# A change to a kernel

A Trainium2 kernel in raw Bass. Each change is traced through the code before it is run; then its result is given, and at the end why.

## The inputs

From the reference program:

~~~python
kernel_name = 'mk_metaformer_d1_conv_nchw256_r2_0886f8'
~~~

The reference program's inputs, by name, type and shape:

~~~text
x: float32 [16, 128, 32, 32]
L0_conv_w_qkv: float32 [768, 128]
L0_conv_w_out: float32 [128, 256]
L0_conv_b_out: float32 [128]
L0_ffn_Wr: float32 [128, 8]
L0_ffn_br: float32 [8]
L0_ffn_W1: float32 [8, 128, 128]
L0_ffn_b1: float32 [8, 128]
L0_ffn_g1: float32 [8, 128]
L0_ffn_be1: float32 [8, 128]
L0_ffn_m1: float32 [8, 128]
L0_ffn_v1: float32 [8, 128]
L0_ffn_W2: float32 [8, 128, 128]
L0_ffn_b2: float32 [8, 128]
L0_ffn_g2: float32 [8, 128]
L0_ffn_be2: float32 [8, 128]
L0_ffn_m2: float32 [8, 128]
L0_ffn_v2: float32 [8, 128]
L0_ffn_Wo: float32 [8, 128, 128]
L0_ffn_bo: float32 [8, 128]
~~~

## The kernel

This version passes the check below. Parts that the changes do not touch are left out, as marked.

~~~python
from contextlib import ExitStack
import numpy as np
import concourse.bass as bass
from concourse import mybir
F32 = mybir.dt.float32
F32R = mybir.dt.float32r
ALU = mybir.AluOpType
ACT = mybir.ActivationFunctionType
AX = mybir.AxisListType
IMAGES, C, SIDE = 16, 128, 32
PIXELS = SIDE * SIDE
CHUNKS = PIXELS // 128
HEADS, HEAD_DIM = 8, 32
LATENT = HEADS * HEAD_DIM
EXPERTS, HIDDEN = 8, 128
BANK = 512
LN_C_EPS, LN_T_EPS, BN_EPS = 1e-6, 1e-5, 1e-3
G1, V1, B1, M1, BE1, G2, V2, B2, M2, BE2 = range(10)
S1, T1, S2 = range(3)
MINUS_HALF, BN_EPS_K, ONE_C, MINUS_ONE = range(4)
CONSTANTS = {MINUS_HALF: -0.5, BN_EPS_K: BN_EPS, ONE_C: 1.0 / C, MINUS_ONE: -1.0}
TWO_MEAN, DIFFERENCE, SQUARES, BETWEEN, MINUS_MEAN, WITHIN, VARIANCE, RSTD, SHIFT = range(9)
def wait(engine, semaphore, count):
    if not isinstance(count, int) or count > 0:
        engine.wait_ge(semaphore, count)
def at(t, n):
    return isinstance(t, int) and t == n
def metaformer_kernel(nc, x, w_qkv, w_out, b_out, Wr, br, W1, W2, Wo, small, bo, ident_in, heads_in, out):
# ... lines 29 to 37 left out
    with ExitStack() as ctx:
        def sb(name, shape, dt=F32):
            return ctx.enter_context(nc.sbuf_tensor(name, shape, dt))
        def sem(name):
            return ctx.enter_context(nc.semaphore(name))
# ... lines 43 to 47 left out
        ident = sb("ident", [128, 128])
        t2 = sb("t2", [HIDDEN, EXPERTS])
        minus_t2 = sb("minus_t2", [HIDDEN, EXPERTS])
        t2_diag = sb("t2_diag", [HIDDEN, EXPERTS, EXPERTS + 1])
# ... lines 52 to 68 left out
        small_sb = sb("small_sb", [HIDDEN, 10, EXPERTS])
        bn_std = sb("bn_std", [HIDDEN, 2, EXPERTS])
        bn_tmp = sb("bn_tmp", [HIDDEN, 2, EXPERTS])
        cols = sb("cols", [HIDDEN, 3, EXPERTS])
        minus_mean = sb("minus_mean", [128, 128])
        xT = sb("xT", [128, CHUNKS, C])
        x1T = sb("x1T", [128, CHUNKS, C])
        ln_wait = sb("ln_wait", [128, CHUNKS])
        const = sb("const", [128, len(CONSTANTS), CHUNKS])
        x_in = [route_all[:, p] for p in (6, 7)]
        x_res = [sb(f"x_res{p}", [C, PIXELS]) for p in range(2)]
        xnT = [as_tokens(n) for n in (4, 5)]
        sb("spacer", [128, 48])
        xn_hi = [sb(f"xn_hi{p}", [C, PIXELS], F32R) for p in range(2)]
        xn_lo = [sb(f"xn_lo{p}", [C, PIXELS], F32R) for p in range(2)]
# ... lines 84 to 94 left out
        xn2T = sb("xn2T", [128, CHUNKS, C])
        xn2 = [sb(f"xn2_{p}", [C, PIXELS]) for p in range(2)]
        st = [sb(f"st{k}", [128, CHUNKS, 6]) for k in range(2)]
        ln = [sb(f"ln{k}", [128, 9, CHUNKS]) for k in range(2)]
        p_tok, p_chan, p_k, p_e, p_g = banks(0, 2), banks(2, 2), banks(4, 2), banks(6, 1), banks(7, 1)
# ... lines 100 to 105 stand in the diff
        res_loaded = [sem(f"res_loaded{p}") for p in range(2)]
        x1_stored = [sem(f"x1_stored{p}") for p in range(2)]
        xn2_stored = [sem(f"xn2_stored{p}") for p in range(2)]
        const_set = sem("const_set")
        wT_done, wk_hi_done, wT_moved = sem("wT_done"), sem("wk_hi_done"), sem("wT_moved")
        bn_step, cols_done, bcast_done, scaled = sem("bn_step"), sem("cols_done"), sem("bcast_done"), sem("scaled")
        shift_done, w1_shifted, w_hi_done, w_split = sem("shift_done"), sem("w1_shifted"), sem("w_hi_done"), sem("w_split")
        k_done, ctx_done, tx_done, y_done = sem("k_done"), sem("ctx_done"), sem("tx_done"), sem("y_done")
        m_done, mx_done, e_done, g_done = sem("m_done"), sem("mx_done"), sem("e_done"), sem("g_done")
        xnt_done, x1t_done, xn2t_done = sem("xnt_done"), sem("x1t_done"), sem("xn2t_done")
        xn2_moved, exp_done, m_hi_done = sem("xn2_moved"), sem("exp_done"), sem("m_hi_done")
        e_moved, xn_hi_done = sem("e_moved"), sem("xn_hi_done")
        copy1_done, copy2_done = sem("copy1_done"), sem("copy2_done")
        g_moved, max_done, negmax_done, ctx_moved = sem("g_moved"), sem("max_done"), sem("negmax_done"), sem("ctx_moved")
        rsum_done, y_moved, stats1_done, m_lo_done = sem("rsum_done"), sem("y_moved"), sem("stats1_done"), sem("m_lo_done")
        x1_done, xn_lo_done, stats2_done, norm2_first = sem("x1_done"), sem("xn_lo_done"), sem("stats2_done"), sem("norm2_first")
        norm1_first = sem("norm1_first")
        stats_done = [stats1_done, stats2_done]
# ... lines 124 to 128 left out
        norm1_done, norm2_last, feat_done = sem("norm1_done"), sem("norm2_last"), sem("feat_done")
# ... lines 130 to 140 left out
        def norm1_split(image):
            return 5 if at(image, 0) else 0
# ... lines 143 to 165 left out
        h2_lo = [sb(f"h2_lo{p}", [HIDDEN, PIXELS], F32R) for p in range(2)] + xn_lo
# ... lines 167 to 178 left out
        t2_ready, wo_t2_done, bo_full_done = sem("t2_ready"), sem("wo_t2_done"), sem("bo_full_done")
# ... lines 180 to 182 left out
        def slots(engine, slot, begin=BRIDGED):
            period = 2 * EXPERTS
            first = L3_LAG + EXPERTS
            for s in range(begin, first):
                slot(s, s, s // EXPERTS)
            trips = (SLOTS - first) // period
            with engine.Fori(0, trips) as i:
                for k in range(first, first + period):
                    slot(period * i + k, k % period, 2 * i + k // EXPERTS)
            for s in range(first + trips * period, SLOTS + L3_LAG):
                slot(s, s % period, s // EXPERTS)
        def exists(s):
            return not isinstance(s, int) or 0 <= s < SLOTS
# ... lines 196 to 204 stand in the diff
            sp.dma_start(bout_sb[:], b_out).then_inc(attn_w, 16)
            sp.dma_start(x_in[1], x[1]).then_inc(in_loaded[1], 16)
            sp.dma_start(bo_sb[:], bo).then_inc(expert_w, 16)
            sp.dma_start(wr_sb[:], Wr).then_inc(expert_w, 16)
            sp.dma_start(br_sb[:], br).then_inc(expert_w, 16)
            for k, w in enumerate((W1, W2, Wo)):
                sp.dma_start(w_raw[:, k], w.rearrange("e c h -> c e h")).then_inc(expert_w, 16)
            def step(t, p, s, a, b, c, f, d):
                q = 1 - p
                if not isinstance(t, int) or -1 <= t < IMAGES - 3:
                    sp.wait_ge(tx_done, t + 2)
                    sp.dma_start(x_in[q], x[t + 3]).then_inc(in_loaded[q], 16)
                if at(t, IMAGES - 3):
# ... lines 218 to 241 left out
            for e in range(SPREAD, EXPERTS):
                sp.dma_start(route_all[:, e, :], route_dram[e:e + 1, :].to_broadcast([128, PIXELS])).then_inc(route_loaded[e], 16)
# ... lines 244 to 262 left out
            for n in range(2):
                sp.wait_ge(last_done, n + 1)
                px = slice(BANK * n, BANK * (n + 1))
# ... lines 266 to 269 left out
        def _(pe):
            pe.wait_ge(ident_loaded, 16)
            def step(t, p, s, a, b, c, f, d):
                q = 1 - p
                if b:
# ... lines 275 to 281 stand in the diff
                        half = slice(128 * j, 128 * (j + 1))
                        mm = pe.matmul(p_g[:, 256 + 128 * j:256 + 128 * (j + 1)], wvT[:, half], gT[:, half], start=True, stop=True)
                    mm.then_inc(ctx_done, 1)
# ... lines 285 to 291 stand in the diff
                    for j in range(2):
                        mm = pe.matmul(p_g[:, 128 * j:128 * (j + 1)], ctxT[:, j, :], woutT[:, j, :], start=True, stop=True)
# ... lines 294 to 300 stand in the diff
                    turn(p_k, lambda n: x_in[p][:, 128 * n:128 * (n + 1)]).then_inc(tx_done, 1)
                if c:
                    pe.wait_ge(y_moved, t)
                    for j in range(2):
                        mm = pe.matmul(p_g[:, 256:384], wqkv_sb[:, j, :], y_sb[:, j, :], start=j == 0, stop=j == 1)
                    mm.then_inc(m_done, 1)
                if at(t, -2):
                    pe.wait_ge(attn_w, 4 * 16)
                    for k in range(4):
                        pe.transpose(p_chan[:, 128 * k:128 * (k + 1)], wqkv_sb[:, 2 + k, :], ident[:])
                    for j in range(2):
                        mm = pe.transpose(p_chan[:, BANK + 128 * j:BANK + 128 * (j + 1)],
                                          wout_sb[:, 128 * j:128 * (j + 1)], ident[:])
                    mm.then_inc(wT_done, 1)
# ... lines 315 to 350 stand in the diff
                    add_g(t, p, 0, 1)
                    turn_e(t, 1, 1)
                    add_g(t, p, 1, 0)
                    add_g(t, p, 1, 1)
            def add_m(q):
                for n in range(2):
                    px = slice(BANK * n, BANK * (n + 1))
                    pe.matmul(p_chan[:, px], mT_hi[:], xn_hi[q][:, px], start=True, stop=False)
                    pe.matmul(p_chan[:, px], mT_hi[:], xn_lo[q][:, px], start=False, stop=False)
                    mm = pe.matmul(p_chan[:, px], mT_lo[:], xn_hi[q][:, px], start=False, stop=True)
                mm.then_inc(mx_done, 1)
            def turn_xn2(image, dst):
                pe.wait_ge(norm2_first, image + 1)
# ... lines 364 to 375 stand in the diff
                                   start=False, stop=True)
                mm.then_inc(shift_done, 1)
            def shifts_through_wo():
                pe.wait_ge(t2_ready, 1)
                for e in range(EXPERTS):
                    mm = pe.matmul(p_g[0:EXPERTS, 256:384], t2_diag[:].rearrange("p e f -> p (e f)")[:, 8 * e:8 * (e + 1)],
                                   w_raw[:, 2, e, :], start=e == 0, stop=e == EXPERTS - 1)
# ... lines 383 to 402 stand in the diff
                    mm.then_inc(k_done, 1)
            def turn_e(t, j, h):
                if h == 0:
                    pe.wait_ge(exp_done, 2 * t + j + 1)
                wait(pe, e_moved, 4 * t + 2 * j + h)
                for n in range(4):
                    chunk = 4 * h + n
                    mm = pe.transpose(p_e[:, 128 * n:128 * (n + 1)], ek[j][:, 128 * chunk:128 * (chunk + 1)], ident[:])
                mm.then_inc(e_done, 1)
            def add_g(t, p, j, h):
# ... lines 413 to 415 left out
                for n in range(4):
                    chunk = 4 * h + n
                    mm = pe.matmul(p_g[:, 128 * j:128 * (j + 1)], xnT[p][:, chunk, :], ekT[j][:, chunk, :],
                                   start=chunk == 0, stop=chunk == CHUNKS - 1)
                if (j, h) == (1, 1):
                    mm.then_inc(g_done, 1)
            def layer(dst, which, e, hi, lo, first, last):
                for w, part in ((w_hi, hi), (w_lo, hi), (w_hi, lo)):
                    for n in range(2):
                        px = slice(BANK * n, BANK * (n + 1))
                        mm = pe.matmul(dst[:, px], w[:, which, e, :], part[:, px],
                                       start=first and w is w_hi and part is hi, stop=last and part is lo, skip_group_check=True)
                return mm
            def half_layer1(dst, s, n):
                px = slice(BANK * n, BANK * (n + 1))
                for w, part in ((w_hi, xs_hi[0]), (w_lo, xs_hi[0]), (w_hi, xs_lo[0])):
                    mm = pe.matmul(dst[:, px], w[:, 0, s, :], part[:, px], start=w is w_hi and part is xs_hi[0],
                                   stop=part is xs_lo[0], skip_group_check=True)
                return mm
            def layer1_into(dst, s):
                layer(dst, 0, s, xs_hi[0], xs_lo[0], True, True).then_inc(l1_done, 1)
            def layer1(s, k, image):
# ... lines 438 to 440 left out
                wait(pe, h1_lo_done, s - 1)
                layer(z1[k % 2], 0, e, xs_hi[p], xs_lo[p], True, True).then_inc(l1_done, 1)
            def layer2(s, k):
                pe.wait_ge(h1_lo_done, s + 1)
                if isinstance(s, int) and s <= EARLY:
                    wait(pe, z2_moved, s)
# ... lines 447 to 467 left out
            turn(p_tok, lambda n: x_res[0][:, 128 * n:128 * (n + 1)]).then_inc(x1t_done, 1)
# ... lines 469 to 484 left out
            half_layer1(p_k, 1, 1).then_inc(l1_done, 1)
# ... lines 486 to 491 left out
            turn(p_late, lambda n: x_res[1][:, 128 * n:128 * (n + 1)]).then_inc(x1t_done, 1)
# ... lines 493 to 498 left out
            turn(p_chan, lambda n: feat[:, n, :]).then_inc(turned, 1)
# ... lines 500 to 514 left out
            turn_part(p_chan, EXPERTS, lambda n: route[:, n, :]).then_inc(routeT_done, 1)
            turn(p_late, lambda n: route[:, n, 0:1].to_broadcast([128, 128])).then_inc(spread, 1)
            pe.wait_ge(h1_lo_done, 5)
            turn(p_k, lambda n: route[:, n, 1:2].to_broadcast([128, 128])).then_inc(spread, 1)
# ... lines 519 to 540 left out
        def _(act):
            def expert_weights_high(k):
                nc.scalar.copy(w_hi[:, k].rearrange("p e h -> p (e h)"),
                               w_raw[:, k].rearrange("p e h -> p (e h)")).then_inc(w_hi_done, 1)
            def step(t, p, s, a, b, c, f, d):
                q = 1 - p
                if c:
                    act.wait_ge(g_done, t)
                    wait(act, ctx_done, t - 1)
                    nc.scalar.copy(gT[:], p_g[:, 0:LATENT]).then_inc(g_moved, 1)
                if b:
                    exp_half(t, p, 0)
                    exp_half(t, p, 1)
                    move_e(t, 0, 0)
                if f:
                    act.wait_ge(x1t_done, t - 1)
                    wait(act, norm2_first, t - 2)
                    wait(act, norm2_last, t - 2)
                    nc.scalar.copy(x1T[:], p_chan).then_inc(copy2_done, 1)
                if c:
# ... lines 561 to 580 stand in the diff
                for r in range(2):
                    if at(t, IMAGES - 2 + r):
                        if r:
# ... lines 584 to 590 stand in the diff
                    move_e(t, 1, 1)
                if f and not at(t, IMAGES - 1):
                    act.wait_ge(ln_done[1], t - 1)
                    wait(act, xn2t_done, t - 2)
                    wait(act, feat_done, t - 2)
                    for n in range(norm2_split(t - 2)):
                        ins = nc.scalar.activation(xn2T[:, n, :], x1T[:, n, :], ACT.Identity,
# ... lines 598 to 609 stand in the diff
                    act.wait_ge(xn2_stored[q], 8 * image - 8 * q)
                nc.scalar.activation(xn2[q][:], src, ACT.Copy, bias=1.0).then_inc(xn2_moved, 1)
            def move_e(t, j, h):
                act.wait_ge(e_done, 4 * t + 2 * j + h + 1)
                wait(act, g_done, t)
                nc.scalar.copy(ekT[j][:, 4 * h:4 * h + 4, :].rearrange("p n d -> p (n d)"), p_e).then_inc(e_moved, 1)
            def exp_half(t, p, j):
                act.wait_ge(negmax_done, 2 * t + j + 1)
                wait(act, e_done, 4 * t + 2 * j - 2)
                if j == 0:
                    wait(act, rsum_done, t - 1)
                nc.scalar.activation(ek[j], k_out[j], ACT.Exp, bias=negmax[:, j:j + 1],
                                     accum_out=sums[p][:, j:j + 1]).then_inc(exp_done, 1)
            def h1_high(s, k, src=None):
                r = k % 2
                act.wait_ge(l1_done, s + 1)
                wait(act, l2_done, s - 1)
                nc.scalar.activation(h1_hi[r][:], z1[r] if src is None else src, ACT.Relu).then_inc(h1_hi_done, 1)
            def z2_out(s):
                act.wait_ge(l2_done, s + 1)
                nc.scalar.copy(z2_early[s], z2).then_inc(z2_moved, 1)
            def h2_high(s, k):
                r = k % RING
                act.wait_ge(h2w_done, s + 1)
                wait(act, l3_done, s - RING + 1)
                nc.scalar.copy(h2_hi[r][:], h2w[r]).then_inc(h2_hi_done, 1)
# ... lines 636 to 638 left out
            nc.scalar.copy(gT[:], p_g[:, 0:LATENT]).then_inc(g_moved, 1)
# ... lines 640 to 642 left out
            nc.scalar.copy(x1T[:], p_tok).then_inc(copy2_done, 1)
# ... lines 644 to 646 left out
            nc.scalar.copy(mT_hi[:], p_g[:, 256:384]).then_inc(m_hi_done, 1)
# ... lines 648 to 650 left out
            act.wait_ge(norm1_done, IMAGES)
            nc.scalar.copy(xT[:], p_late).then_inc(copy2_done, 1)
# ... lines 653 to 656 left out
            nc.scalar.mul(feat_most[:], p_chan, 1.0 / IMAGES).then_inc(feat_most_moved, 1)
# ... lines 658 to 666 left out
            nc.scalar.copy(routeT[:], y[0:EXPERTS, :]).then_inc(routeT_moved, 1)
            act.wait_ge(spread, 1)
            nc.scalar.copy(route_all[:, 0, :], p_late).then_inc(spread_moved[0], 1)
            act.wait_ge(spread, 2)
            nc.scalar.copy(route_all[:, 1, :], p_k).then_inc(spread_moved[1], 1)
            h2_high(0, 0)
            act.wait_ge(bias_done, 1)
            nc.scalar.copy(bias_out, y).then_inc(bias_moved, 1)
# ... lines 675 to 678 left out
            def slot(s, k, image):
# ... lines 680 to 683 left out
                if k % EXPERTS == 4 and exists(s + EXPERTS):
                    p = 1 - k // EXPERTS
                    act.wait_ge(xs_loaded[p], 8 * image + (16 if p else 24))
                    wait(act, l1_done, s - 4)
                    nc.scalar.copy(xs_hi[p][:], xs_in[p][:]).then_inc(xs_hi_done, 1)
            slots(act, slot)
        @block.vector
        def _(dve):
            flat = [w_raw[:, k].rearrange("p e h -> p (e h)") for k in range(3)]
            def low_part(k, count):
                dve.wait_ge(w_hi_done, count)
                nc.vector.tensor_tensor(w_lo[:, k].rearrange("p e h -> p (e h)"), flat[k],
                                        w_hi[:, k].rearrange("p e h -> p (e h)").bitcast(F32), ALU.subtract).then_inc(w_split, 1)
            def step(t, p, s, a, b, c, f, d):
                q = 1 - p
# ... lines 699 to 715 stand in the diff
                    for j in range(2):
                        ins = nc.vector.tensor_tensor(ctxT[:, j, :], p_g[:, 256 + 128 * j:256 + 128 * (j + 1)], heads[:], ALU.mult)
                    ins.then_inc(ctx_moved, 1)
                    dve.wait_ge(exp_done, 2 * t)
                    nc.vector.reciprocal(rsum[:], sums[q][:]).then_inc(rsum_done, 1)
                    dve.wait_ge(rsum_done, t)
                    dve.wait_ge(y_done, t)
                    wait(dve, m_done, t - 1)
# ... lines 724 to 734 stand in the diff
                    nc.vector.tensor_tensor(mT_lo[:], p_g[:, 256:384], mT_hi[:].bitcast(F32), ALU.subtract).then_inc(m_lo_done, 1)
                if f:
                    halves(1, x1T, t - 2)
# ... lines 738 to 749 stand in the diff
                    dve.wait_ge(res_loaded[q], 8 * t + (0 if q else 8))
                    nc.vector.scalar_tensor_tensor(out=x_res[q][:], in0=p_chan, scalar=bout_sb[:, 0:1], in1=x_res[q][:],
                                                   op0=ALU.add, op1=ALU.add).then_inc(x1_done, 1)
                if at(t, IMAGES - 1):
                    h1_low(0, 0, p_tok)
                    norm2_part(IMAGES - 3, x1T)
# ... lines 756 to 769 stand in the diff
                dve.wait_ge((copy1_done, copy2_done)[k], image + 1)
                for n in range(first, last):
                    ins = nc.vector.bn_stats(st[k][:, n, :], tokens[:, n, :])
                return ins
            def norm2_part(image, tokens):
# ... lines 775 to 777 left out
                for n in range(norm2_split(image)):
                    ins = nc.vector.tensor_scalar(xn2T[:, n, :], tokens[:, n, :], ln[1][:, RSTD, n:n + 1],
                                                  ln[1][:, SHIFT, n:n + 1], ALU.mult, ALU.add)
                ins.then_inc(norm2_first, 1)
            def statistics(k, image, eps):
                h, o = st[k], ln[k]
                dve.wait_ge(stats_done[k], image + 1)
                wait(dve, ln_done[k], image)
                nc.vector.tensor_tensor(o[:, TWO_MEAN], h[:, :, 1], h[:, :, 4], ALU.add)
                nc.vector.tensor_tensor(o[:, DIFFERENCE], h[:, :, 1], h[:, :, 4], ALU.subtract)
                nc.vector.tensor_tensor(o[:, SQUARES], h[:, :, 2], h[:, :, 5], ALU.add).then_inc(sums_done[k], 1)
                dve.wait_ge(sums_done[k], image + 1)
                nc.vector.scalar_tensor_tensor(out=o[:, BETWEEN], in0=o[:, DIFFERENCE], scalar=0.25, in1=o[:, DIFFERENCE],
                                               op0=ALU.mult, op1=ALU.mult)
                nc.vector.tensor_scalar(o[:, MINUS_MEAN], o[:, TWO_MEAN], -0.5, None, ALU.mult)
                nc.vector.tensor_scalar(o[:, WITHIN], o[:, SQUARES], 1.0 / C, eps, ALU.mult, ALU.add).then_inc(terms_done[k], 1)
                dve.wait_ge(terms_done[k], image + 1)
                nc.vector.tensor_tensor(o[:, VARIANCE], o[:, WITHIN], o[:, BETWEEN], ALU.add).then_inc(var_done[k], 1)
            def head_max(t, j):
                for n in range(2):
                    dve.wait_ge(k_done, 4 * t + 2 * j + n + 1)
                    nc.vector.tensor_reduce(rawmax[:, j, n:n + 1], k_out[j][:, BANK * n:BANK * (n + 1)], AX.X, ALU.max).then_inc(max_done, 1)
                dve.wait_ge(max_done, 4 * t + 2 * j + 2)
                wait(dve, exp_done, 2 * t + j - 1)
                nc.vector.tensor_scalar(negmax[:, j:j + 1], rawmax[:, j, 0:1], rawmax[:, j, 1:2], -1.0,
                                        ALU.max, ALU.mult).then_inc(negmax_done, 1)
            def h1_low(s, k, src=None):
                r = k % 2
                dve.wait_ge(h1_hi_done, s + 1)
                nc.vector.scalar_tensor_tensor(out=h1_lo[r][:], in0=z1[r] if src is None else src, scalar=0.0, in1=h1_hi[r][:].bitcast(F32),
                                               op0=ALU.max, op1=ALU.subtract).then_inc(h1_lo_done, 1)
            def weigh(s, k):
# ... lines 810 to 818 left out
                wait(dve, h2_hi_done, s - RING + 1)
                wait(dve, h2_lo_done, s - RING + 1)
                nc.vector.scalar_tensor_tensor(out=h2w[k % RING], in0=z, scalar=minus_t2[:, e:e + 1], in1=route_all[:, e, :],
                                               op0=ALU.max, op1=ALU.mult).then_inc(h2w_done, 1)
            def finish(b, p):
                dve.wait_ge(l3_done, EXPERTS * (b + 1))
                dve.wait_ge(x1_biased, b + 1)
                nc.vector.tensor_tensor(x_res[p][:], y, x_res[p][:], ALU.add).then_inc(out_done, 1)
# ... lines 827 to 829 left out
            for j in range(2):
                ins = nc.vector.tensor_tensor(ctxT[:, j, :], p_g[:, 256 + 128 * j:256 + 128 * (j + 1)], heads[:], ALU.mult)
            ins.then_inc(ctx_moved, 1)
            dve.wait_ge(exp_done, 2 * IMAGES)
# ... lines 834 to 838 left out
            for j in range(2):
                ins = nc.vector.tensor_scalar(y_sb[:, j, :], p_g[:, 128 * j:128 * (j + 1)], rsum[:, j:j + 1], None, ALU.mult)
            ins.then_inc(y_moved, 1)
            halves_part(1, x1T, IMAGES - 2, 3, CHUNKS).then_inc(stats_done[1], 1)
            dve.wait_ge(m_hi_done, IMAGES)
            nc.vector.tensor_tensor(mT_lo[:], p_g[:, 256:384], mT_hi[:].bitcast(F32), ALU.subtract).then_inc(m_lo_done, 1)
# ... lines 845 to 847 left out
            nc.vector.scalar_tensor_tensor(out=x_res[1][:], in0=p_chan, scalar=bout_sb[:, 0:1], in1=x_res[1][:],
                                           op0=ALU.add, op1=ALU.add).then_inc(x1_done, 1)
# ... lines 850 to 858 left out
            nc.vector.scalar_tensor_tensor(out=featT, in0=p_chan, scalar=1.0 / IMAGES, in1=feat_most[:],
                                           op0=ALU.mult, op1=ALU.add).then_inc(feat_moved, 1)
            dve.wait_ge(logits_done, 1)
            nc.vector.tensor_tensor(logits[:], p_late[:, 0:CHUNKS * EXPERTS].rearrange("p (n e) -> p n e", e=EXPERTS),
                                    br_sb[:].unsqueeze(1).to_broadcast([128, CHUNKS, EXPERTS]), ALU.add).then_inc(step_done, 1)
# ... lines 864 to 866 left out
            nc.vector.tensor_tensor(shifted[:], logits[:], top[:].unsqueeze(2).to_broadcast([128, CHUNKS, EXPERTS]),
                                    ALU.subtract).then_inc(step_done, 1)
            dve.wait_ge(grown_done, 1)
            nc.vector.tensor_reduce(total[:], grown[:], AX.X, ALU.add).then_inc(step_done, 1)
# ... lines 871 to 873 left out
            nc.vector.tensor_tensor(route[:], grown[:], share[:].unsqueeze(2).to_broadcast([128, CHUNKS, EXPERTS]),
                                    ALU.mult).then_inc(route_done, 1)
# ... lines 876 to 891 left out
            for n in range(2):
                dve.wait_ge(l3_done, SLOTS + n)
                px = slice(BANK * n, BANK * (n + 1))
                nc.vector.tensor_tensor(x_res[1][:, px], y[:, px], x_res[1][:, px], ALU.add).then_inc(last_done, 1)
        @block.gpsimd
        def _(pool):
            nc.gpsimd.memset(minus_mean[:], -1.0 / 128).then_inc(const_set, 1)
            nc.gpsimd.memset(feat[:], 0.0).then_inc(const_set, 1)
            nc.gpsimd.memset(t2_diag[:], 0.0).then_inc(const_set, 1)
            for k, value in CONSTANTS.items():
                nc.gpsimd.memset(const[:, k], value).then_inc(const_set, 1)
            pool.wait_ge(const_set, 3 + len(CONSTANTS))
            steps = [0]
            def bn(ins):
                steps[0] += 1
# ... lines 907 to 926 stand in the diff
                nc.gpsimd.tensor_tensor(o[:, RSTD], o[:, VARIANCE], const[:, MINUS_HALF], ALU.pow).then_inc(rstd_done[k], 1)
                pool.wait_ge(rstd_done[k], image + 1)
                nc.gpsimd.tensor_tensor(o[:, SHIFT], o[:, MINUS_MEAN], o[:, RSTD], ALU.mult).then_inc(ln_done[k], 1)
            def norm(k, dst, src, chunks, done):
                nc.gpsimd.tensor_tensor(ln_wait[:], const[:, ONE_C], const[:, ONE_C], ALU.add)
                for n in chunks:
                    ins = nc.gpsimd.tensor_scalar(dst[:, n, :], src[:, n, :], ln[k][:, RSTD, n:n + 1], ln[k][:, SHIFT, n:n + 1],
                                                  ALU.mult, ALU.add)
                ins.then_inc(done, 1)
            def split_low(b, p):
                pool.wait_ge(xs_hi_done, b + 1)
                nc.gpsimd.tensor_tensor(xs_lo[p][:], xs_in[p][:], xs_hi[p][:].bitcast(F32), ALU.subtract).then_inc(xs_lo_done, 1)
            def h2_low(s, k):
                r = k % RING
                pool.wait_ge(h2_hi_done, s + 1)
                nc.gpsimd.tensor_tensor(h2_lo[r][:], h2w[r], h2_hi[r][:].bitcast(F32), ALU.subtract).then_inc(h2_lo_done, 1)
            def step(t, p, s, a, b, c, f, d):
                q = 1 - p
# ... lines 945 to 951 stand in the diff
                    wait(pool, feat_done, t - 3)
                    nc.gpsimd.tensor_tensor(feat[:], feat[:], xn2T[:], ALU.add).then_inc(feat_done, 1)
                if f:
                    statistics(1, t - 2)
                    pool.wait_ge(ln_done[1], t - 1)
                    wait(pool, xn2t_done, t - 2)
                    wait(pool, feat_done, t - 2)
                    norm(1, xn2T, x1T, range(norm2_split(t - 2), CHUNKS), norm2_last)
                if s:
                    wait(pool, norm1_done, t + 2)
                    statistics(0, t + 2)
                if at(t, IMAGES - 2):
                    split_low(0, 0)
            rounds(pool, step)
            def bias_x1(b, p):
                pool.wait_ge(x1_loaded[p], 8 * b + (8 if p else 16))
                nc.gpsimd.tensor_tensor(x_res[p][:], x_res[p][:], bias_out, ALU.add).then_inc(x1_biased, 1)
            def add_feature(image):
# ... lines 970 to 972 left out
                nc.gpsimd.tensor_tensor(feat[:], feat[:], xn2T[:], ALU.add).then_inc(feat_done, 1)
            add_feature(IMAGES - 3)
            split_low(1, 1)
            for image, tokens in ((IMAGES - 2, x1T), (IMAGES - 1, xT)):
                statistics(1, image)
# ... lines 978 to 1027 left out
~~~

## The check

Each version is built for the chip and then run in the instruction-level simulator with its race detector on. The run must end, and the outputs must be finite and agree with the reference within bounds. A version can fail by a data race, a semaphore race, a deadlock, NaN or inf, wrong values, a read of memory that it has not written, or a refusal by the build. The simulator fills memory that was never written with NaN and refuses most reads of bytes that still belong to an earlier tile.

## Change 1, to the kernel above

~~~diff
--- before.py
+++ after.py
@@ -100,6 +100,9 @@
         k_out = [p_k, p_tok]
         p_late = banks(6, 2)
         ident_loaded, small_loaded = sem("ident_loaded"), sem("small_loaded")
+        x0_loaded, x0_turned, x0_copied = sem("x0_loaded"), sem("x0_turned"), sem("x0_copied")
+        xn0_turned, xn0_hi_done, xn0_lo_done = sem("xn0_turned"), sem("xn0_hi_done"), sem("xn0_lo_done")
+        first_cols_done = sem("first_cols_done")
         attn_w = sem("attn_w")
         expert_w = sem("expert_w")
         in_loaded = [sem(f"in_loaded{p}") for p in range(2)]
@@ -196,9 +199,10 @@
         block = ctx.enter_context(nc.Block())
         @block.sync
         def _(sp):
-            sp.dma_start(x_in[0], x[0]).then_inc(in_loaded[0], 16)
+            sp.dma_start(ident[:], ident_in).then_inc(ident_loaded, 16)
+            sp.dma_start(x_in[0][:, 0:BANK], x[0][:, 0:BANK]).then_inc(x0_loaded, 16)
+            sp.dma_start(x_in[0][:, BANK:PIXELS], x[0][:, BANK:PIXELS]).then_inc(in_loaded[0], 16)
             sp.dma_start(small_sb[:], small).then_inc(small_loaded, 16)
-            sp.dma_start(ident[:], ident_in).then_inc(ident_loaded, 16)
             sp.dma_start(wqkv_sb[:], w_qkv.rearrange("(t p) c -> p t c", p=128)).then_inc(attn_w, 16)
             sp.dma_start(wout_sb[:], w_out).then_inc(attn_w, 16)
             sp.dma_start(heads[:], heads_in).then_inc(attn_w, 16)
@@ -275,7 +279,14 @@
                     k_half(t, p, 0)
                     k_half(t, p, 1)
                 if at(t, 0):
+                    pe.wait_ge(expert_w, 6 * 16)
+                    shifts_through_wo()
+                    turn_e(t, 0, 0)
                     shift_weights()
+                if at(t, 1):
+                    pe.wait_ge(w1_shifted, 1)
+                    pe.wait_ge(cols_done, 1)
+                    spread_scales(p_chan, S2)
                 if c:
                     pe.wait_ge(g_moved, t)
                     for j in range(2):
@@ -285,7 +296,7 @@
                 if f:
                     pe.wait_ge(x1_done, t - 1)
                     turn(p_chan, lambda n: x_res[p][:, 128 * n:128 * (n + 1)]).then_inc(x1t_done, 1)
-                if b:
+                if b and not at(t, 0):
                     turn_e(t, 0, 0)
                 if c:
                     pe.wait_ge(ctx_moved, t)
@@ -294,7 +305,12 @@
                     mm.then_inc(y_done, 1)
                 if d and not s:
                     turn_xn2(t - 3, p_k)
-                if s:
+                if at(t, -2):
+                    pe.wait_ge(x0_loaded, 16)
+                    turn_part(p_k, 128, lambda n: x_in[0][:, 128 * n:128 * (n + 1)], 0, 4).then_inc(x0_turned, 1)
+                    pe.wait_ge(in_loaded[0], 16)
+                    turn_part(p_k, 128, lambda n: x_in[0][:, 128 * n:128 * (n + 1)], 4, CHUNKS).then_inc(tx_done, 1)
+                elif s:
                     pe.wait_ge(in_loaded[p], 8 * t + (24 if p else 32))
                     if not b:
                         wait(pe, copy1_done, t + 2)
@@ -315,36 +331,33 @@
                 if at(t, 0):
                     turn_e(t, 0, 1)
                 if at(t, -1):
+                    pe.wait_ge(norm1_first, 1)
+                    turn_part(p_tok, 128, lambda n: xnT[0][:, n, :], 0, 4).then_inc(xn0_turned, 1)
+                    pe.wait_ge(norm1_done, 1)
+                    turn_part(p_tok, 128, lambda n: xnT[0][:, n, :], 4, CHUNKS).then_inc(xnt_done, 1)
                     pe.wait_ge(wT_moved, 1)
-                    pe.wait_ge(cols_done, 1)
-                    spread_scales(p_late, S2)
+                    pe.wait_ge(first_cols_done, 1)
                     spread_scales(p_chan, S1)
-                if a:
-                    pe.wait_ge(norm1_done, t + 2)
-                    if at(t, -1):
-                        pe.wait_ge(norm1_first, 1)
-                    if b:
-                        pe.wait_ge(exp_done, 2 * t + 2)
-                    turn(p_tok, lambda n: xnT[q][:, n, :]).then_inc(xnt_done, 1)
+                if b and a and not at(t, 0):
+                    turn_xn(t, q)
                 if at(t, IMAGES - 1):
                     pe.wait_ge(exp_done, 2 * IMAGES)
                     pe.wait_ge(xs_lo_done, 1)
                     layer1_into(p_tok, 0)
                 if b and not at(t, 0):
                     turn_e(t, 0, 1)
-                if at(t, -1):
-                    pe.wait_ge(scaled, 1)
-                    shifts_through_wo()
                 if c:
                     pe.wait_ge(m_lo_done, t)
                     if f:
                         pe.wait_ge(copy2_done, t - 1)
                     else:
-                        pe.wait_ge(w1_shifted, 1)
+                        pe.wait_ge(scaled, 2)
                     add_m(q)
                 if b:
                     add_g(t, p, 0, 0)
                     turn_e(t, 1, 0)
+                    if at(t, 0):
+                        turn_xn(t, q)
                     if d and s:
                         pe.wait_ge(copy1_done, t + 3)
                         turn_xn2(t - 3, p_k)
@@ -364,12 +377,16 @@
                 pe.wait_ge(norm2_last, image + 1)
                 wait(pe, xn2_moved, image)
                 turn(dst, lambda n: xn2T[:, n, :]).then_inc(xn2t_done, 1)
+            def turn_xn(t, q):
+                pe.wait_ge(norm1_done, t + 2)
+                pe.wait_ge(exp_done, 2 * t + 2)
+                turn(p_tok, lambda n: xnT[q][:, n, :]).then_inc(xnt_done, 1)
             def spread_scales(dst, col):
                 for e in range(EXPERTS):
                     mm = pe.transpose(dst[:, 128 * e:128 * (e + 1)], cols[:, col, e:e + 1].to_broadcast([128, 128]), ident[:])
                 mm.then_inc(bcast_done, 1)
             def shift_weights():
-                pe.wait_ge(scaled, 2)
+                pe.wait_ge(scaled, 1)
                 for e in range(EXPERTS):
                     pe.matmul(p_chan[:, 128 * e:128 * (e + 1)], minus_mean[:], w_raw[:, 0, e, :], start=True, stop=False)
                     mm = pe.matmul(p_chan[:, 128 * e:128 * (e + 1)], cols[:, T1, e:e + 1].to_broadcast([128, 128]), ident[:],
@@ -383,20 +400,25 @@
                 mm.then_inc(wo_t2_done, 1)
             def turn(dst, chunk):
                 return turn_part(dst, 128, chunk)
-            def turn_part(dst, rows, chunk):
-                for n in range(CHUNKS):
+            def turn_part(dst, rows, chunk, first=0, last=CHUNKS):
+                for n in range(first, last):
                     mm = pe.transpose(dst[0:rows, 128 * n:128 * (n + 1)], chunk(n), ident[:])
                 return mm
             def k_half(t, p, j):
                 half = slice(128 * j, 128 * (j + 1))
                 if j == 0:
-                    pe.wait_ge(xn_lo_done, t + 1)
+                    if at(t, 0):
+                        pe.wait_ge(xn0_lo_done, 1)
+                    else:
+                        pe.wait_ge(xn_lo_done, t + 1)
                     if isinstance(t, int) and t <= 3:
                         pe.wait_ge(copy1_done, t + 2)
                     else:
                         pe.wait_ge(xn2_moved, t - 3)
                 for n in range(2):
                     px = slice(BANK * n, BANK * (n + 1))
+                    if at(t, 0) and (j, n) == (0, 1):
+                        pe.wait_ge(xn_lo_done, 1)
                     for w, xs in ((wkT_hi, xn_hi), (wkT_lo, xn_hi), (wkT_hi, xn_lo)):
                         mm = pe.matmul(k_out[j][:, px], w[:, half], xs[p][:, px],
                                        start=w is wkT_hi and xs is xn_hi, stop=xs is xn_lo)
@@ -561,20 +583,32 @@
                     act.wait_ge(m_done, t)
                     wait(act, mx_done, t - 1)
                     nc.scalar.copy(mT_hi[:], p_g[:, 256:384]).then_inc(m_hi_done, 1)
-                if b:
+                if b and not at(t, 0):
                     move_e(t, 0, 1)
                 if d and not s:
                     xn2_out(t - 3, q, p_k)
-                if s:
+                if at(t, -2):
+                    act.wait_ge(x0_turned, 1)
+                    nc.scalar.copy(x1T[:, 0:4, :].rearrange("p n c -> p (n c)"), p_k[:, 0:BANK]).then_inc(x0_copied, 1)
+                    act.wait_ge(tx_done, 1)
+                    nc.scalar.copy(x1T[:, 4:CHUNKS, :].rearrange("p n c -> p (n c)"), p_k[:, BANK:PIXELS]).then_inc(copy1_done, 1)
+                elif s:
                     act.wait_ge(tx_done, t + 3)
-                    wait(act, norm1_done, t + 2)
-                    if at(t, -1):
-                        act.wait_ge(norm1_first, 1)
+                    if b:
+                        act.wait_ge(norm1_done, t + 2)
                     nc.scalar.copy(xT[:], p_k).then_inc(copy1_done, 1)
                 if at(t, -2):
                     act.wait_ge(wT_done, 1)
                     nc.scalar.copy(wkT_hi[:], p_chan[:, 0:LATENT]).then_inc(wk_hi_done, 1)
-                if a:
+                if at(t, 0):
+                    move_e(t, 0, 1)
+                    move_e(t, 1, 0)
+                if at(t, -1):
+                    act.wait_ge(xn0_turned, 1)
+                    nc.scalar.copy(xn_hi[0][:, 0:BANK], p_tok[:, 0:BANK]).then_inc(xn0_hi_done, 1)
+                    act.wait_ge(xnt_done, 1)
+                    nc.scalar.copy(xn_hi[0][:, BANK:PIXELS], p_tok[:, BANK:PIXELS]).then_inc(xn_hi_done, 1)
+                elif a:
                     act.wait_ge(xnt_done, t + 2)
                     wait(act, mx_done, t)
                     nc.scalar.copy(xn_hi[q][:], p_tok).then_inc(xn_hi_done, 1)
@@ -584,7 +618,7 @@
                             h1_high(0, 0, p_tok)
                         act.wait_ge(xs_loaded[r], 16)
                         nc.scalar.copy(xs_hi[r][:], xs_in[r][:]).then_inc(xs_hi_done, 1)
-                if b:
+                if b and not at(t, 0):
                     move_e(t, 1, 0)
                     if d and s:
                         xn2_out(t - 3, q, p_k)
@@ -598,12 +632,14 @@
                                                    bias=ln[1][:, SHIFT, n:n + 1], scale=ln[1][:, RSTD, n:n + 1])
                     ins.then_inc(norm2_first, 1)
                 if at(t, 0):
-                    act.wait_ge(scaled, 2)
+                    act.wait_ge(expert_w, 6 * 16)
                     expert_weights_high(2)
                 if at(t, 1):
-                    expert_weights_high(1)
                     act.wait_ge(w1_shifted, 1)
                     expert_weights_high(0)
+                if at(t, 2):
+                    act.wait_ge(scaled, 2)
+                    expert_weights_high(1)
             def xn2_out(image, q, src):
                 act.wait_ge(xn2t_done, image + 1)
                 if not isinstance(image, int) or image >= 2:
@@ -699,17 +735,16 @@
                 if at(t, -1):
                     dve.wait_ge(ln_done[0], 1)
                     for n in range(norm1_split(0)):
-                        ins = nc.vector.tensor_scalar(xnT[0][:, n, :], xT[:, n, :], ln[0][:, RSTD, n:n + 1],
+                        ins = nc.vector.tensor_scalar(xnT[0][:, n, :], x1T[:, n, :], ln[0][:, RSTD, n:n + 1],
                                                       ln[0][:, SHIFT, n:n + 1], ALU.mult, ALU.add)
                     ins.then_inc(norm1_first, 1)
-                if at(t, -1):
-                    dve.wait_ge(expert_w, 6 * 16)
-                    for k, scales in ((1, p_late), (0, p_chan)):
-                        dve.wait_ge(bcast_done, 2 - k)
-                        nc.vector.tensor_tensor(flat[k], flat[k], scales, ALU.mult).then_inc(scaled, 1)
                 if b:
                     for j in range(2):
                         head_max(t, j)
+                        if at(t, 0) and j == 0:
+                            halves_part(0, xT, 1, 4, CHUNKS).then_inc(stats_done[0], 1)
+                            statistics(0, 1, LN_C_EPS)
+                            scale_weights(0)
                 if c:
                     dve.wait_ge(ctx_done, t)
                     wait(dve, y_done, t - 1)
@@ -724,11 +759,13 @@
                     for j in range(2):
                         ins = nc.vector.tensor_scalar(y_sb[:, j, :], p_g[:, 128 * j:128 * (j + 1)], rsum[:, j:j + 1], None, ALU.mult)
                     ins.then_inc(y_moved, 1)
+                if at(t, 1):
+                    scale_weights(1)
                 if at(t, 0):
                     dve.wait_ge(wo_t2_done, 1)
                     nc.vector.tensor_tensor(bo_full[:], p_g[0:EXPERTS, 256:384], bo_sb[:], ALU.add).then_inc(bo_full_done, 1)
                     dve.wait_ge(shift_done, 1)
-                    dve.wait_ge(scaled, 2)
+                    dve.wait_ge(scaled, 1)
                     nc.vector.tensor_tensor(flat[0], flat[0], p_chan, ALU.add).then_inc(w1_shifted, 1)
                 if c:
                     dve.wait_ge(m_hi_done, t)
@@ -738,12 +775,26 @@
                     statistics(1, t - 2, LN_T_EPS)
                 if s and b:
                     halves(0, xT, t + 2)
-                if a:
+                if at(t, -1):
+                    halves_part(0, xT, 1, 0, 4)
+                    dve.wait_ge(xn0_hi_done, 1)
+                    nc.vector.tensor_tensor(xn_lo[0][:, 0:BANK], p_tok[:, 0:BANK], xn_hi[0][:, 0:BANK].bitcast(F32),
+                                            ALU.subtract).then_inc(xn0_lo_done, 1)
+                    dve.wait_ge(xn_hi_done, 1)
+                    nc.vector.tensor_tensor(xn_lo[0][:, BANK:PIXELS], p_tok[:, BANK:PIXELS], xn_hi[0][:, BANK:PIXELS].bitcast(F32),
+                                            ALU.subtract).then_inc(xn_lo_done, 1)
+                elif a:
                     dve.wait_ge(xn_hi_done, t + 2)
                     nc.vector.tensor_tensor(xn_lo[q][:], p_tok, xn_hi[q][:].bitcast(F32), ALU.subtract).then_inc(xn_lo_done, 1)
-                if s and not b:
-                    halves(0, xT, t + 2)
-                if s:
+                if at(t, -2):
+                    dve.wait_ge(x0_copied, 1)
+                    for n in range(4):
+                        nc.vector.bn_stats(st[0][:, n, :], x1T[:, n, :])
+                    dve.wait_ge(copy1_done, 1)
+                    for n in range(4, CHUNKS):
+                        ins = nc.vector.bn_stats(st[0][:, n, :], x1T[:, n, :])
+                    ins.then_inc(stats_done[0], 1)
+                if s and not at(t, -1):
                     statistics(0, t + 2, LN_C_EPS)
                 if c:
                     dve.wait_ge(mx_done, t)
@@ -756,14 +807,18 @@
                 if at(t, 1):
                     low_part(2, 1)
                 if at(t, 2):
-                    low_part(1, 2)
+                    low_part(0, 2)
                 if at(t, 3):
-                    low_part(0, 3)
+                    low_part(1, 3)
                 if at(t, -2):
                     dve.wait_ge(wk_hi_done, 1)
                     nc.vector.tensor_tensor(wkT_lo[:], p_chan[:, 0:LATENT], wkT_hi[:].bitcast(F32), ALU.subtract)
                     nc.vector.tensor_copy(wvT[:], p_chan[:, LATENT:2 * LATENT])
                     nc.vector.tensor_copy(woutT[:].rearrange("p j c -> p (j c)"), p_chan[:, BANK:BANK + LATENT]).then_inc(wT_moved, 1)
+            def scale_weights(k):
+                dve.wait_ge(expert_w, 6 * 16)
+                dve.wait_ge(bcast_done, k + 1)
+                nc.vector.tensor_tensor(flat[k], flat[k], p_chan, ALU.mult).then_inc(scaled, 1)
             def halves(k, tokens, image):
                 halves_part(k, tokens, image, 0, CHUNKS).then_inc(stats_done[k], 1)
             def halves_part(k, tokens, image, first, last):
@@ -907,20 +962,25 @@
                 ins.then_inc(bn_step, 1)
                 pool.wait_ge(bn_step, steps[0])
             pool.wait_ge(small_loaded, 16)
-            for k, (g, v, b, m, be, s) in enumerate(((G1, V1, B1, M1, BE1, S1), (G2, V2, B2, M2, BE2, S2))):
+            def scales(k, g, v, s):
                 bn(nc.gpsimd.tensor_tensor(bn_std[:, k], small_sb[:, v], const[:, BN_EPS_K], ALU.add))
                 bn(nc.gpsimd.tensor_tensor(bn_tmp[:, k], bn_std[:, k], const[:, MINUS_HALF], ALU.pow))
                 bn(nc.gpsimd.tensor_tensor(cols[:, s], bn_tmp[:, k], small_sb[:, g], ALU.mult))
-                bn(nc.gpsimd.tensor_tensor(bn_std[:, k], small_sb[:, b], small_sb[:, m], ALU.subtract))
-                bn(nc.gpsimd.tensor_tensor(bn_tmp[:, k], bn_std[:, k], cols[:, s], ALU.mult))
-                if k == 0:
-                    bn(nc.gpsimd.tensor_tensor(bn_std[:, k], bn_tmp[:, k], small_sb[:, be], ALU.add))
-                    bn(nc.gpsimd.tensor_tensor(cols[:, T1], bn_std[:, k], const[:, ONE_C], ALU.mult))
-                else:
-                    nc.gpsimd.tensor_tensor(t2[:], bn_tmp[:, k], small_sb[:, be], ALU.add).then_inc(cols_done, 1)
-            pool.wait_ge(cols_done, 1)
-            nc.gpsimd.tensor_tensor(minus_t2[:], t2[:], const[:, MINUS_ONE], ALU.mult)
-            nc.gpsimd.tensor_copy(t2_diag[:, :, 0], t2[:]).then_inc(t2_ready, 1)
+            def first_layer():
+                scales(0, G1, V1, S1)
+                bn(nc.gpsimd.tensor_tensor(bn_std[:, 0], small_sb[:, B1], small_sb[:, M1], ALU.subtract))
+                bn(nc.gpsimd.tensor_tensor(bn_tmp[:, 0], bn_std[:, 0], cols[:, S1], ALU.mult))
+                bn(nc.gpsimd.tensor_tensor(bn_std[:, 0], bn_tmp[:, 0], small_sb[:, BE1], ALU.add))
+                nc.gpsimd.tensor_tensor(cols[:, T1], bn_std[:, 0], const[:, ONE_C], ALU.mult).then_inc(first_cols_done, 1)
+            def second_layer():
+                scales(1, G2, V2, S2)
+                bn(nc.gpsimd.tensor_tensor(bn_std[:, 1], small_sb[:, B2], small_sb[:, M2], ALU.subtract))
+                bn(nc.gpsimd.tensor_tensor(bn_tmp[:, 1], bn_std[:, 1], cols[:, S2], ALU.mult))
+                nc.gpsimd.tensor_tensor(t2[:], bn_tmp[:, 1], small_sb[:, BE2], ALU.add).then_inc(cols_done, 1)
+                pool.wait_ge(cols_done, 1)
+                nc.gpsimd.tensor_tensor(minus_t2[:], t2[:], const[:, MINUS_ONE], ALU.mult)
+                nc.gpsimd.tensor_copy(t2_diag[:, :, 0], t2[:]).then_inc(t2_ready, 1)
+            first_layer()
             def statistics(k, image):
                 o = ln[k]
                 pool.wait_ge(var_done[k], image + 1)
@@ -945,7 +1005,9 @@
                 if a:
                     pool.wait_ge(ln_done[0], t + 2)
                     wait(pool, g_done, t)
-                    norm(0, xnT[q], xT, range(norm1_split(t + 1), CHUNKS), norm1_done)
+                    norm(0, xnT[q], x1T if at(t, -1) else xT, range(norm1_split(t + 1), CHUNKS), norm1_done)
+                if at(t, -1):
+                    second_layer()
                 if d:
                     pool.wait_ge(norm2_first, t - 2)
                     pool.wait_ge(norm2_last, t - 2)
~~~

### Trace

1. Hunks, in order.
- Semaphores: seven new names (x0_loaded, x0_turned, x0_copied, xn0_turned, xn0_hi_done, xn0_lo_done, first_cols_done).
- SP: ident first; image 0 in two column halves.
- PE t=0: `shifts_through_wo`, `turn_e(t,0,0)` and `shift_weights` come early. PE t=1: `spread_scales(p_chan, S2)`.
- PE t=-2: two-part turn into p_k. PE t=-1: two-part turn of xnT[0] into p_tok, then S1 into p_chan. `turn_xn` comes late at t=0. `add_m` waits on scaled 2.
- `shift_weights` waits on scaled 1; `turn_part` gains a range; `k_half` waits per half at t=0.
- ACT: image 0 goes to x1T in halves; xn_hi[0] in halves; the `move_e` calls are regrouped at t=0; the weight copies are reordered.
- DVE: norm from x1T; `scale_weights` at t=0 and t=1; image 1 statistics move to t=0; xn_lo[0] in halves; `low_part` reordered.
- Pool: BN work split into `first_layer` and `second_layer`; norm reads x1T at t=-1.

2. Does image 0 still count right? The second half gives in_loaded[0] 16, and PE waits for both semaphores. SP loads x[2] into x_in[0] after tx_done 1, which follows both turns. At t=0 PE waits for 32, which is 16+16. The counts agree.

3. Is p_k shared safely at t=-2? ACT reads p_k[:, 0:512], bank 4, after x0_turned, while PE writes chunks 4 to 7, bank 5. The two accesses are in different banks, and the PSUM page of the Trainium skill places collisions per bank and quadrant. ACT's second copy waits for tx_done 1. At t=-1 PE waits for copy1_done 1 before it rewrites p_k. Closed.

4. Who writes x1T before its first reader? DVE waits for x0_copied, then copy1_done 1. Its norm waits for ln_done[0] 1. Pool waits for the same, and that follows from var_done after all eight bn_stats. `norm1_split(0)` is 5, so DVE writes chunks 0-4 and Pool 5-7. PE takes chunks 0-3 after norm1_first and the rest after norm1_done as well. Every chunk is covered.

5. p_tok at t=-1: ACT reads bank 0 after xn0_turned while PE writes bank 1. DVE reads bank 0 after xn0_hi_done and bank 1 after xn_hi_done 1. `k_half(0,p,0)` starts with xn0_lo_done and waits for xn_lo_done 1 before n=1, which also frees p_tok for j=1. For p_k it waits for copy1_done 2. No gap there.

6. Does the delayed image 1 statistic block anything? Pool at t=-1 waits for var_done[0] 2. DVE supplies it at t=0 after head_max(0,0), which needs k_done 1 and 2. PE needs only xn0_lo_done, xn_lo_done and copy1_done 2 for those. `second_layer` stands ahead of that Pool wait, so t2_ready arrives too. No cycle.

7. Weights: bcast_done 1 comes from the S1 spread at t=-1, after wT_moved has drained p_chan and after first_cols_done. DVE's `scale_weights(0)` reads p_chan and gives scaled 1; PE's shift matmuls wait for it. minus_mean is covered because Pool waits for const_set before first_cols_done. The bank 7 access of `add_g` against the bo_full read turns on left-out lines 413-415, so nothing is rested on it.

8. Removed ACT waits: the xT copy at t=-1 no longer needs norm1_done, since image 0 now lives in x1T. At t=0 `if b` keeps `norm1_done, 2`, which follows image 1's statistics and norm. That access is ordered.

9. Now the transposes of ek, four per image. PE's turn_e(0,0,0) needs exp_done 1 and e_moved 0; it gives e_done 1. ACT's move_e(0,0,0) gives e_moved 1. PE's turn_e(0,0,1) needs e_moved 1; e_done 2. ACT copies xT and runs the new block, `move_e(t, 0, 1)` and `move_e(t, 1, 0)`. The first gives e_moved 2. PE's turn_e(0,1,0) needs 2; e_done 3. The second gives e_moved 3. PE then runs turn_xn, add_g(0,p,0,1) and turn_e(0,1,1), which needs 3 and gives e_done 4.

10. Who performs move_e(0,1,1)? Before the change, `if b:` stood at old line 587, `move_e(t, 1, 0)` at 588, `if d and s:` at 589, `xn2_out` at 590 and `move_e(t, 1, 1)` at 591. Hunk -584,7 ends at 590, so 591 follows directly, indented 20 spaces, and belongs to the `if` at 16 spaces. That header is now `if b and not at(t, 0):`. At t=0 the guard is false, so move_e(0,1,1) is skipped together with move_e(0,1,0). The new block restores only the calls (0,1) and (1,0).

11. Could another line raise e_moved to 4? Only `move_e` increments it. ACT's next call in order is move_e(1,0,0) at t=1, which begins with `act.wait_ge(e_done, 4 * t + 2 * j + h + 1)`, that is 5. The fifth e_done comes from PE's turn_e(1,0,0), reached through `if b and not at(t, 0)`. With h == 0 it waits for exp_done 3 and then `wait(pe, e_moved, 4 * t + 2 * j + h)`, which is 4. e_moved stays at 3: PE waits for ACT's fourth move, and ACT can offer it only after PE's fifth turn.

12. Does this rest on the left-out lines of `add_g`? If they wait for e_moved 4 before add_g(0,p,1,1), PE stops there already, g_done 1 never comes, and ACT stops at `act.wait_ge(g_done, t)` with t=1. If they do not, step 11 closes the cycle anyway. Both branches stop.

13. Remaining places. At t=1 `spread_scales(p_chan, S2)` waits for w1_shifted and cols_done, and `add_m` then waits for scaled 2, with `scale_weights(1)` between them on DVE; that is consistent. `low_part(0, 2)` and `low_part(1, 3)` match the ACT order 2, 0, 1. The new operands are plain SBUF and PSUM slices on engines that may use them, and Pool touches no PSUM.

14. Weighing: the early-half accesses are ordered by steps 3 to 5. The lost fourth move of image 0 is certain on every schedule and is met at the end of round 0 or the beginning of round 1, long before outputs exist. The forecast is a hang between PE and ACT over e_moved and e_done.

Verdict before the run: it deadlocks (chance of passing: 3 in 100).

### Result

The version deadlocked.

~~~text
DeadlockException: Deadlock detected!
simulate(): machine quiescent with 33 timeline(s) still parked — deadlock:
  core 0 I-2391: parked on SemWait { wait: SyncWait { sync_type: semaphore, id: 138, ant_name: Some("g_done"), wait_mode: sem_ge_imm, wait_value: Some(1), wait_reg: None }, receive_overhead_ns: 8 }
  core 0 I-3223: parked on SemWait { wait: SyncWait { sync_type: semaphore, id: 131, ant_name: Some("k_done"), wait_mode: sem_ge_imm, wait_value: Some(5), wait_reg: None }, receive_overhead_ns: 7 }
  core 0 I-4299: parked on SemWait { wait: SyncWait { sync_type: semaphore, id: 138, ant_name: Some("g_done"), wait_mode: sem_ge_imm, wait_value: Some(1), wait_reg: None }, receive_overhead_ns: 35 }
[cut]
~~~

## Trying a fix

Steps 10 to 12 found this: `move_e(0, 1, 1)` is lost. The cut message parks two waits at g_done 1 and one at k_done 5, the first of `head_max(1, 0)`, so PE likely stops in `add_g`. ACT must regain that call alone, after its xn_hi copy.

~~~diff
--- before.py
+++ after.py
@@ -619,6 +619,7 @@
                         act.wait_ge(xs_loaded[r], 16)
                         nc.scalar.copy(xs_hi[r][:], xs_in[r][:]).then_inc(xs_hi_done, 1)
-                if b and not at(t, 0):
-                    move_e(t, 1, 0)
+                if b:
+                    if not at(t, 0):
+                        move_e(t, 1, 0)
                     if d and s:
                         xn2_out(t - 3, q, p_k)
~~~

At t=0 `move_e(0, 1, 1)` follows the copy that waits for xnt_done 2. PE raises that in `turn_xn`, before `turn_e(t, 1, 1)` gives e_done 4, so the orders agree and e_moved reaches 4. Later rounds keep their calls. The remaining risk is a fault behind the deadlock, mainly the bank 7 read for `bo_full` beside `add_g`, which turns on left-out lines. The other counts agree, so a pass is likely. Chance of passing: 86 in 100.

The patched version passed the check.

The pass confirms that the lost fourth move of image 0 was the fault, and no second one showed; the patched version was not run on a chip. The patch cures it and gives up nothing of the change: `move_e(t, 1, 0)` keeps its earlier place at t=0. That PE stopped in `add_g` was a guess at left-out lines, which the run does not settle. The bank 7 access beside `add_g` drew no complaint.

## Why change 1 failed

A wait for a count needs increments that add up to it; the rule comes from the code, where `e_moved` must gain four for each image. Before the change the plain `if b:` gave image 0 its fourth. The hang page of the Trainium skill lists unsatisfiable semaphore waits as a cause of hangs, so a chip would hang too (not run).

The trace in hindsight. The verdict before the run was right. Steps 10 and 11 decided it and hold: the first placed `move_e(t, 1, 1)`, which lies beyond the hunk, under the changed guard, and the second showed that nothing else raises `e_moved` to 4. Step 12 left open whether the left-out lines of `add_g` wait for the fourth move; the first result fits its first branch, though the message as printed names no `e_moved` wait. Step 14 named `e_done` for the hang; with `g_done` 1 never reached, ACT cannot pass `act.wait_ge(g_done, t)` at t=1, so that detail of its forecast was off. Step 7 set aside the bank 7 access because of the same left-out lines, and step 3 took bank numbers from `banks(4, 2)`, whose definition is not printed. The repair touches neither place, and the patched version passed in the simulator.

To carry over. When a guard is narrowed, list every statement in its body, including those beyond the end of the hunk, and recount the semaphore increments for the excluded round.
